# A change to a kernel

A Trainium2 kernel in raw Bass. Each change is traced through the code before it is run; then its result is given, and at the end why.

## The inputs

The reference program's inputs, by name, type and shape:

~~~text
x: float32 [4, 256, 256]
ctx_1024: float32 [4, 256, 128]
L0_attn_q_kernel: float32 [256, 2048]
L0_attn_k_kernel: float32 [256, 512]
L0_attn_v_kernel: float32 [256, 512]
L0_attn_out_kernel: float32 [2048, 256]
L0_xattn_Wq: float32 [128, 128]
L0_xattn_bq: float32 [128]
L0_xattn_Wk: float32 [128, 128]
L0_xattn_bk: float32 [128]
L0_ffn_shared_w1: float32 [2, 256, 176]
L0_ffn_shared_b1: float32 [2, 176]
L0_ffn_shared_w2: float32 [2, 176, 256]
L0_ffn_shared_b2: float32 [2, 256]
L0_ffn_routed_w1: float32 [16, 256, 176]
L0_ffn_routed_b1: float32 [16, 176]
L0_ffn_routed_w2: float32 [16, 176, 256]
L0_ffn_routed_b2: float32 [16, 256]
L0_ffn_centroids: float32 [16, 256]
L0_ffn_bias: float32 [16]
~~~

## The kernel

This version passes the check below. Parts that the changes do not touch are left out, as marked.

~~~python
from contextlib import ExitStack
import itertools
import numpy as np
import concourse.bass as bass
from concourse import mybir
F32 = mybir.dt.float32
F32R = mybir.dt.float32r
ALU = mybir.AluOpType
ACT = mybir.ActivationFunctionType
AX = mybir.AxisListType
P = 128
B, T, C = 4, 256, 256
KC = C // P
TT = T // P
NT = B * TT
H, HK, D = 16, 4, 128
G = H // HK
W = 128
SCALE = float(1.0 / np.sqrt(D))
MASKED = -1e30
CX = 128
CROSS = 2 * D + 64
NS, NR, KR, FF = 2, 16, 4, 176
NE = NS + NR
F = NE * FF
NC = -(-F // P)
LAST = F - (NC - 1) * P
UNGATED = NS * FF // P
TOP = NC - 1
UP_COLS = LAST + NR
DOWN_ROWS = LAST + NR + NS
NI = 2 * NC
AFTER = 3
EPS = 1e-5
THETA = 10000.0
N = B * T
HALF = 512
NEVER = -3e38
FAR = 3e38
I32 = mybir.dt.int32
RSQRT_BITS = 0x5F3759DF
NEWTON = 3
NEWTON_STEPS = 2 + 3 * NEWTON
SLOT_AT = {"q0": -1.25, "k0": -1, "q1": -0.75, "q2": -0.5, "q3": 1.75,
           "k1": 2.75, "q4": 4.75, "v1": 5.5, "v0": 6.5, "q5": 7.25, "q6": 7.75, "q7": 11,
           "n": 25.5, "m0": 26.5, "m1": 26.75, "y": 29.35}
WINDOW = -2.5
def in_window(at):
    w = int((at - WINDOW) // H)
    return w, at - H * w
SLOTS = sorted(SLOT_AT, key=lambda s: in_window(SLOT_AT[s])[1])
NSLOT = len(SLOTS)
LATE = [s for s in SLOTS if in_window(SLOT_AT[s])[0] == 1]
FILLS = [(turn, s) for turn in range(B + 1) for s in SLOTS if (turn if s in LATE else turn < B)]
ROPES = [s for s in SLOTS if s[0] in "kq"]
NROPE = len(ROPES)
SPLITS = [s for s in SLOTS if s[0] == "v"]
NSPLIT = len(SPLITS)
LAST_M = [s for s in SLOTS if s[0] == "m"][-1]
LAST_V = [s for s in SLOTS if s[0] == "v"][-1]
RING = 2
AHEAD = RING
WORK_AT = {
    "pe": {"score": 0, "slot": 0, "turn": 3, "values0": 7.25, "values1": 9, "out0": 9.25,
           "out1": 11},
    "act": {"next x": 11.6, "slot": 0, "exp": 0.74, "probs_hi": 3, "heads_hi0": 7.25, "heads_hi1": 9.25,
            "normed 1": 25.2, "normed 2": 28.95},
    "dve": {"slot": 0, "top": -0.5, "recip": 0.74, "probs_lo": 3, "heads_lo0": 7.25, "heads_lo1": 9,
            "residual": 22.75, "moments 1": 23, "moments 2": 26.75},
    "pool": {"next x": 11.7, "slot": 0, "normalise": 0.5, "norm 1": 22.75, "norm 2": 26.75, "keep": 28.75},
}
LATER = {"act": {"y": -0.05}, "dve": {"n": -0.5, "m0": -0.75, "m1": -0.25, "y": -0.25}}
PIECE_NAMES = ["q0", "k", "q1", "q2", "v", "q3", "o0", "o1", "o2", "o3"]
PIECE_AT = dict(zip(PIECE_NAMES, (-2.1, -2.05, -2.0, 2.2, 2.3, 5.4, 6.6, 8.1, 10.1, 12.1)))
ONCE_AT = {
# ... lines 76 to 80 left out
            "e_top 2": 2.6, "e_rsum 2": 3.3, "e_top 3": 3.55, "e_rsum 3": 4.3},
    "pool": {"x": -2.45, "e_norm 0": -0.85, "e_norm 1": 0.6, "e_norm 2": 3.3, "e_norm 3": 4.4},
}
def window_order(engine):
    events = []
    for work, lag in WORK_AT[engine].items():
        if work == "slot":
            events += [(SLOT_AT[s] + lag + LATER.get(engine, {}).get(s, 0), work, s) for s in SLOTS if engine != "pool" or s in ROPES]
        elif work in ("residual", "keep") or " " in work:
            events.append((lag, work, 0))
        elif work[-1] in "01":
            events += [(G * g + lag, work, g) for g in range(HK)]
        else:
            events += [(h + lag, work, h) for h in range(H)]
    turns = [(in_window(at)[1], in_window(at)[0], work, of) for at, work, of in events]
    assert all(window in (0, 1) for _, window, _, _ in turns), engine
    turns += [(at, "once", name, 0) for name, at in ONCE_AT[engine].items()]
    if engine in ("act", "dve"):
        turns += [(PIECE_AT[name], "once", "piece", PIECE_NAMES.index(name)) for name in PIECE_NAMES]
    return [(window, work, of) for _, window, work, of in sorted(turns, key=lambda e: e[0])]
def take_turn(engine, b, windows, doers):
    for window, work, of in window_order(engine):
        if window not in windows:
            continue
        if window == "once":
            doers["once"](work, of)
        else:
            doers[work](b - window, of)
def slot_count(b, s):
    turn = b + (s in LATE)
    if isinstance(turn, int):
        return FILLS.index((turn, s)) + 1
    return NSLOT * turn - len(LATE) + SLOTS.index(s) + 1
def freed_count(b, s):
    turn, n = b + (s in LATE), SLOTS.index(s)
    if isinstance(turn, int):
        before = [i for i, (_, other) in enumerate(FILLS[:slot_count(b, s) - 1]) if (n - SLOTS.index(other)) % 2 == 0]
        return before[-1] + 1 if before else 0
    return NSLOT * turn - len(LATE) + n - 1
def rope_count(b, s):
    return NROPE * b + ROPES.index(s) + 1
def split_count(b, s):
    return NSPLIT * b + SPLITS.index(s) + 1
def head_count(b, h):
    return H * b + h + 1 + AHEAD
def place(engine, name):
    return ORDER[engine].index(name) + 1
def pv_count(b, g, blk):
    return 2 * HK * b + 2 * g + blk + 2
def half_of(i):
    return divmod(i, NC)
def rows_of(i):
    return LAST if i % NC == TOP else P
def up_cols(c):
    return UP_COLS if c == TOP else P
def down_rows(c):
    return DOWN_ROWS if c == TOP else P
def is_top(i):
    return i % NC == TOP
def nth_up(i):
    return i - i // NC
def step_of(u):
    return u + u // (NC - 1)
NU = 2 * (NC - 1)
def split_place(c):
    return 1 if c == TOP else c + 2
def gate_count(i):
    h, c = half_of(i)
    return h * (NC - UNGATED) + c - UNGATED + 1
def gate_parts(i):
    c = i % NC
    parts, row, end = [], max(c * P, NS * FF), c * P + rows_of(i)
    while row < end:
        expert = row // FF
        stop = min(end, (expert + 1) * FF)
        parts.append((expert - NS, row - c * P, stop - c * P))
        row = stop
    return parts
def down_count(i):
    return i + 1 - (i >= NC)
NORM_TILES = ((0, 4), (4, 6), (6, 7), (7, 8))
NORM_ORDER = [("stats", 0), ("var", 0), ("shift", 0), ("stats", 1), ("var", 1), ("stats", 2), ("shift", 1),
              ("var", 2), ("stats", 3), ("var", 3), ("shift", 2), ("shift", 3)]
STORED_BY_ACT = 6
BY_DVE = (0, 1, 7)
BY_ACT = (2, 3, 4, 5, 6)
def final_count(work, g):
    count = 0
    for w, n in NORM_ORDER:
        a, z = NORM_TILES[n]
        count += {"stats": z - a, "var": z - a, "shift": 2 if n < len(NORM_TILES) - 1 else 1}[w]
        if (w, n) == (work, g):
            return count
def gates_loaded(i):
    return 16 * sum(len(gate_parts(j)) for j in range(i % 3, i + 1, 3) if j % NC >= UNGATED)
def rope_tables():
    fraction = np.arange(0, D, 2, dtype=np.float32) / np.float32(D)
    timescale = np.float32(THETA) ** fraction
    angle = np.arange(T, dtype=np.float32)[:, None] / timescale[None, :]
    cos, sin = np.cos(angle).T, np.sin(angle).T
    cos_t = np.concatenate([cos, cos], 0)
    sin_t = np.concatenate([-sin, sin], 0)
    return cos_t, sin_t
def window_mask():
    p, j = np.arange(W)[:, None], np.arange(2 * W)[None, :]
    return np.where((j >= p) & (j <= p + W), np.float32(0), np.float32(MASKED)).astype(np.float32)
def decoder_layer(nc, x, xt, cross_0, cross_1, pieces, w1, w2, small, tables_c, ident_c, out, gates_d):
    es = ExitStack()
    with es:
        def sb(name, shape, dt=F32, where=es):
            return where.enter_context(nc.sbuf_tensor(name, shape, dt))
        def sem(name):
            return es.enter_context(nc.semaphore(name))
        bank = [es.enter_context(nc.psum_tensor(f"bank{i}", [P, HALF], F32)) for i in range(8)]
# ... lines 195 to 202 left out
        bn = sb("bn", [P, TT, 6])
        var_eps = sb("var_eps", [P, TT])
        negated = sb("negated", [P, 2, TT])
        newton = sb("newton", [P, 3, TT])
        factor = sb("factor", [P, TT])
        unused = sb("unused", [P, 1])
        small_sb = sb("small_sb", [P, NC + NR])
        b1_cols, gbias_sb = small_sb[:, 0:NC], small_sb[:, NC:NC + NR]
        ntop = sb("ntop", [P, 2, 2])
        psums = sb("psums", [P, RING, 2])
        rsums = sb("rsums", [P, RING, 2])
        ln_stats = sb("ln_stats", [P, NT, 6])
        ln_mv = sb("ln_mv", [P, NT, 2])
# ... lines 216 to 219 left out
        HT = NT // 2
        SC = NR + 4
# ... lines 222 to 229 left out
        att = ExitStack()
# ... lines 231 to 239 left out
        xT_hi = sb("xT_hi", [P, KC, T], F32R, att)
        xT_lo = sb("xT_lo", [P, KC, T], F32R, att)
        tables = sb("tables", [P, 2 * HALF], F32, att)
        cos_t, sin_t, mask = tables[:, 0:T], tables[:, T:2 * T], tables[:, 2 * T:2 * T + 2 * W]
        swapped = sb("swapped", [P, 2, HALF], F32, att)
        by_cos = sb("by_cos", [P, 2, HALF], F32, att)
        by_sin = sb("by_sin", [P, 2, HALF], F32, att)
        queryT = sb("queryT", [P, 4, 2, T], F32, att)
        keyT = sb("keyT", [P, HK, T], F32, att)
        scores = sb("scores", [P, 2, 3 * W], F32, att)
        probs = sb("probs", [P, RING, 3 * W], F32, att)
        nprobs = sb("nprobs", [P, RING, 3 * W], F32, att)
        v_hi = sb("v_hi", [P, TT, HK * D], F32R, att)
# ... lines 253 to 267 left out
        cross.close()
        wo_hi = sb("wo_hi", [P, H, C], F32R, att)
        wo_lo = sb("wo_lo", [P, H, C], F32R, att)
        att.close()
        x2T_hi = sb("x2T_hi", [P, KC, N], F32R)
        x2T_lo = sb("x2T_lo", [P, KC, N], F32R)
        raw = ExitStack()
        w1_raw = sb("w1_raw", [P, KC, F + NR], F32, raw)
        w2_raw = sb("w2_raw", [P, NC, C], F32, raw)
        raw.close()
        w1_lo = sb("w1_lo", [P, KC, F + NR], F32R)
        w2_lo = sb("w2_lo", [P, NC, C], F32R)
        left = 2 * KC * (H + 2 * HK) * D + TT * C - KC * (F + NR) - NC * C
        assert 2 * KC * N == 4096 and left >= 0
        pad = sb("pad", [P, left])
        EARLY = 9
# ... lines 284 to 294 left out
        GATE_ROWS = slice(LAST, LAST + NR + NS)
        ld_ident, ld_tables, ld_res = sem("ld_ident"), sem("ld_tables"), sem("ld_res")
        ld_xt, x_hi_done, x_done = sem("ld_xt"), sem("x_hi_done"), sem("x_done")
        ld_stage = [sem(f"ld_stage{i}") for i in range(4)]
        w_hi, w_lo = sem("w_hi"), sem("w_lo")
        projected, emptied = sem("projected"), sem("emptied")
        swap_done, rope_mul, rope_add = sem("swap_done"), sem("rope_mul"), sem("rope_add")
        split_hi = sem("split_hi")
        scored, score_read = sem("scored"), sem("score_read")
        exp_done, rsum_done, norm_done = sem("exp_done"), sem("rsum_done"), sem("norm_done")
        turned, pT_hi_done, pT_done = sem("turned"), sem("pT_hi_done"), sem("pT_done")
        pv_done, oT_hi_done, oT_done = sem("pv_done"), sem("oT_hi_done"), sem("oT_done")
        attn_done, res_done = sem("attn_done"), sem("res_done")
# ... lines 308 to 328 left out
        def heads4(t, j):
            return t[:, :, j * HALF:(j + 1) * HALF]
# ... lines 331 to 334 left out
        PIECES = [by_name[name] for name in PIECE_NAMES]
        def piece_low(e, name):
            e.wait_ge(w_lo, PIECE_NAMES.index(name) + 1)
        def stage_view(n):
            return stage[:, n % 4, :].rearrange("p (k n) -> p k n", k=PIECES[n][2])
        def place_of(c):
            n = split_place(c) - 1
            return (w_early, n) if n < EARLY else (w_late, n - EARLY)
        def w1_hi(c, k):
            t, at = place_of(c)
            return t[:, at, k * P:k * P + up_cols(c)]
        def w1_hi_both(c):
            t, at = place_of(c)
            return t[:, at, 0:KC * P].rearrange("p (k f) -> p k f", k=KC)[:, :, 0:up_cols(c)]
        def w2_hi(c):
            t, at = place_of(c)
            return t[0:down_rows(c), at, KC * P:KC * P + C]
        def w1_part(w, c, k=None):
            cols = slice(c * P, c * P + up_cols(c))
            return w[:, :, cols] if k is None else w[:, k, cols]
        def w2_part(w, c):
            return w[0:down_rows(c), c, :]
        W_CHUNKS = ((0, UNGATED), (UNGATED, 8), (8, 16), (16, TOP), (TOP, NC))
        def w_group(c):
            return [g for g, (a, z) in enumerate(W_CHUNKS) if a <= c < z][0]
# ... lines 360 to 363 left out
        Y_PLACE = [(6, 0), (6, 1), (7, 0), (7, 1), (0, 0), (0, 1), (1, 0), (5, 0)]
        def y_tile(t):
            b, half = Y_PLACE[t]
            return bank[b][:, half * C:(half + 1) * C]
        def starts_bank(t):
            return Y_PLACE[t][1] == 0
        def hid_of(i):
            h, c = half_of(i)
            return top_hid[h][0:DOWN_ROWS, :] if c == TOP else hid[:, nth_up(i) % 2, :]
        def is_last(b, g, blk):
            return isinstance(b, int) and b == B - 1 and g == HK - 1 and blk == 1
        def pv_of(b, g, blk):
            return prob_bank[1] if is_last(b, g, blk) else pv_bank
        E_BANK = [6, 7, 6, 7]
# ... lines 378 to 380 left out
        def _(sp):
# ... lines 382 to 394 left out
            def load_next_x(b):
                sp.wait_ge(x_done, b + 1)
                sp.dma_start(xraw[:].rearrange("p k t -> p (k t)"),
                             xt[bass.ds(b + 1, 1)].rearrange("a p n -> p (a n)")).then_inc(ld_xt, 16)
# ... lines 399 to 410 left out
            def store_gates(h):
                sp.wait_ge(gatesT_done, h + 1)
                sp.dma_start(gates_d[h], top_hid[h][LAST:LAST + NR, :]).then_inc(gates_out, 16)
                sp.wait_ge(gates_out, 16 * (h + 1))
            def load_gates(i):
                for expert, a, z in gate_parts(i):
                    sp.dma_start(gate_rows[a:z, i % 3, :],
                                 gates_d[i // NC, expert:expert + 1, :].broadcast_to((z - a, HALF))).then_inc(ld_gates[i % 3], 16)
            def store_x(t):
                if t in BY_DVE:
                    sp.wait_ge(x3_by_dve, BY_DVE.index(t) + 1)
                else:
                    sp.wait_ge(x3_by_act, BY_ACT.index(t) + 1)
                sp.dma_start(out_v[:, t, :], res[:, t, :]).then_inc(stored, 16)
            store_gates(0)
# ... lines 426 to 444 left out
        def _(e):
            def keep_busy(n):
                for _ in range(n):
                    nc.tensor.matmul(bank[2][:], idle_rows[:, 0:P], idle_rows[:, 0:HALF], start=True, stop=True)
            def three(o, sh, sl, mh, ml, first, last, **kw):
                nc.tensor.matmul(o, sh, mh, start=first, stop=False, **kw)
                nc.tensor.matmul(o, sh, ml, start=False, stop=False, **kw)
                return nc.tensor.matmul(o, sl, mh, start=False, stop=last, **kw)
            def up_top(h):
                e.wait_ge(w1_done, split_place(TOP))
                e.wait_ge(emptied, slot_count(2 * h + 1 if h else 2, "y"))
                if h == 1:
                    e.wait_ge(oT_done, pv_count(B - 1, HK - 1, 1))
                cols = slice(h * HALF, (h + 1) * HALF)
                for k in range(KC):
                    mm = three(top_bank[h][0:UP_COLS, :], w1_hi(TOP, k), w1_part(w1_lo, TOP, k),
                               x2T_hi[:, k, cols], x2T_lo[:, k, cols], k == 0, k == KC - 1)
                mm.then_inc(top_up_done, 1)
            def turn_logits(h):
                e.wait_ge(logits_out, h + 1)
                rows = slice(LAST, LAST + NR)
                for t in range(HT):
                    mm = nc.tensor.transpose(logits[:, t * NR:(t + 1) * NR], top_hid[h][rows, t * P:(t + 1) * P],
                                             ident[rows, rows])
                mm.then_inc(routed, 1)
            def turn_gates(h):
                e.wait_ge(gates_done, h + 1)
                for t in range(HT):
                    own = gates[:, h, t * (NR + NS):t * (NR + NS) + DOWN_ROWS]
                    mm = nc.tensor.transpose(gates_bank[0:DOWN_ROWS, t * P:(t + 1) * P], own, ident[:])
                mm.then_inc(gates_turned, 1)
# ... lines 476 to 511 left out
            def down_pair(i, u):
                return down_tiles(i, (2 * u, 2 * u + 1))
            def down_tiles(i, tiles):
                h, c = half_of(i)
                n, r = down_rows(c), i % 3
                for t in tiles:
                    tok = slice(t * P, (t + 1) * P)
                    mm = three(y_tile(HT * h + t), hid_hi[0:n, r, tok], hid_lo[0:n, r, tok], w2_hi(c), w2_part(w2_lo, c),
                               c == 0 and starts_bank(HT * h + t), c == NC - 1, skip_group_check=True)
                    if c == NC - 1:
                        mm.then_inc(y_tile_done, 1)
                return mm
            def slot(b, s):
                n, kind, j = SLOTS.index(s), s[0], int(s[1:] or 0)
                o = proj_bank[n % 2]
# ... lines 527 to 556 left out
            def score(b, h):
                s = h // 2
                needed = max((f"q{s}", f"k{h // 8}"), key=ROPES.index)
                e.wait_ge(rope_add, rope_count(b, needed))
                e.wait_ge(score_read, head_count(b, h - 2))
                q = queryT[:, s % 4, h % 2, :]
                o = score_bank[h % 2]
                nc.tensor.matmul(o[:, 0:W], q[:, 0:W], keyT[:, h // G, 0:W], start=True, stop=True)
                nc.tensor.matmul(o[:, W:3 * W], q[:, W:2 * W], keyT[:, h // G, :],
                                 start=True, stop=True).then_inc(scored, 1)
            def turn(b, h):
                if isinstance(b, int) and b == 0 and h == 0:
                    e.wait_ge(ld_ident, 16)
                e.wait_ge(norm_done, head_count(b, h))
                e.wait_ge(pT_done, head_count(b, h - 2))
                for k in range(3):
                    mm = nc.tensor.transpose(prob_bank[h % 2][:, k * W:(k + 1) * W],
                                             nprobs[:, h % RING, k * W:(k + 1) * W], ident[:])
                mm.then_inc(turned, 1)
# ... lines 576 to 607 left out
            def step(mm, name):
                assert ORDER["pe"][n[0]] == name, (ORDER["pe"][n[0]], name)
                n[0] += 1
                mm.then_inc(pe, 1)
            def after(engine, name):
                e.wait_ge({'act': act, 'dve': dve}[engine], place(engine, name))
            def once(work, of):
                if work[:-2] == "cross":
                    h = int(work[-1])
# ... lines 617 to 645 left out
            doers = {"slot": slot, "score": score, "turn": turn, "once": once,
                     "values0": lambda b, g: values(b, g, 0), "values1": lambda b, g: values(b, g, 1),
                     "out0": lambda b, g: project_out(b, g, 0), "out1": lambda b, g: project_out(b, g, 1)}
            e.wait_ge(idle_set, 1)
            keep_busy(1)
            take_turn("pe", 0, (0, "once"), doers)
            with e.Fori(1, B) as b:
                take_turn("pe", b, (0, 1), doers)
            z = B - 1
            score(z, 14)
            score(z, 15)
            turn(z, 11)
            up_top(0)
# ... lines 659 to 699 left out
        def _(e):
            def piece(n):
                e.wait_ge(ld_stage[n % 4], 16 * (n // 4 + 1))
                nc.scalar.copy(PIECES[n][0], stage_view(n)).then_inc(w_hi, 1)
            def split(c):
                if c == TOP:
                    e.wait_ge(rope_add, NROPE * B)
                    e.wait_ge(projected, max(slot_count(B - 1, s) for s in SLOTS if s[0] in "kqv"))
                if split_place(c) - 1 == EARLY:
                    e.wait_ge(pv_done, pv_count(B - 1, HK - 1, 1))
                g = w_group(c)
                e.wait_ge(ld_w[g], 32)
                nc.scalar.copy(w1_hi_both(c), w1_part(w1_raw, c)).then_inc(w1_hi_done, 1)
                nc.scalar.copy(w2_hi(c), w2_part(w2_raw, c)).then_inc(w2_hi_done, 1)
            def relu(i):
                u = nth_up(i)
                e.wait_ge(z_done, u + 1)
                if u >= 2:
                    e.wait_ge(hid_done, step_of(u - 2) + 1)
                nc.scalar.activation(hid[:, u % 2, :], z_bank[u % 3][:], ACT.Relu,
                                     bias=b1_cols[:, i % NC:i % NC + 1]).then_inc(relu_done, 1)
            def top_out(h):
                e.wait_ge(top_up_done, h + 1)
                nc.scalar.copy(top_hid[h][LAST:UP_COLS, :], top_bank[h][LAST:UP_COLS, :]).then_inc(logits_out, 1)
                nc.scalar.activation(top_hid[h][0:LAST, :], top_bank[h][0:LAST, :], ACT.Relu,
                                     bias=b1_cols[0:LAST, TOP:NC]).then_inc(top_relu_done, 1)
            def hid_high(i):
                h, c = half_of(i)
                if is_top(i):
                    e.wait_ge(gatesT_done, h + 1)
                    e.wait_ge(gated, gate_count(i))
                elif c < UNGATED:
                    e.wait_ge(relu_done, nth_up(i) + 1)
                else:
                    e.wait_ge(gated, gate_count(i))
                if i >= 3:
                    e.wait_ge(y_done, down_count(i - 3))
                nc.scalar.copy(hid_hi[0:down_rows(c), i % 3, :], hid_of(i)).then_inc(hid_hi_done, 1)
            def score_exp(h):
                e.wait_ge(routed, h + 1)
                nc.scalar.activation(sig[:].rearrange("p t r -> p (t r)"), logits, ACT.Exp, scale=-1.0).then_inc(score_exp_done, 1)
            def final_std(g):
                a, o = NORM_TILES[g]
                e.wait_ge(eps_set, 1)
                e.wait_ge(final, final_count("var", g))
                nc.scalar.activation(ln_std[:, a:o], ln_mv[:, a:o, 1:2].rearrange("p t a -> p (t a)"), ACT.Sqrt,
                                     bias=ln_eps[:, 0:1]).then_inc(std_done, 1)
            def final_scale(g, tiles):
                e.wait_ge(final, final_count("shift", g))
                for t in tiles:
                    if t in BY_ACT:
                        nc.scalar.activation(res[:, t, :], y_tile(t), ACT.Identity, bias=ln_shift[:, t:t + 1],
                                             scale=ln_rstd[:, t:t + 1]).then_inc(x3_by_act, 1)
            def split_x(b):
                e.wait_ge(ld_xt, 16 * (b + 1))
                nc.scalar.copy(xT_hi[:], xraw[:]).then_inc(x_hi_done, 1)
            def slot(b, s):
                n, kind, j = SLOTS.index(s), s[0], int(s[1:] or 0)
# ... lines 758 to 761 left out
                if kind == "y":
                    e.wait_ge(w_lo, len(PIECES))
                    e.sem_inc(act_passed, 1)
                    nc.scalar.copy(x2T_hi[:, :, bass.ds(b * T, T)],
                                   o[:].rearrange("p (k t) -> p k t", k=KC)).then_inc(x2_hi_done, 1)
                elif kind == "v":
                    nc.scalar.copy(v_hi[:, j, :], o[:]).then_inc(split_hi, 1)
                else:
                    r = ROPES.index(s)
                    if not (isinstance(b, int) and b == 0 and r < 2):
                        e.wait_ge(rope_mul, rope_count(b, s) - 2)
                    half = D // 2
                    nc.scalar.copy(swapped[0:half, r % 2, :], o[half:D, :])
                    nc.scalar.copy(swapped[half:D, r % 2, :], o[0:half, :]).then_inc(swap_done, 1)
            def softmax_exp(b, h):
                u, w = h % 2, h % RING
                e.wait_ge(score_read, head_count(b, h))
                e.wait_ge(norm_done, head_count(b, h - RING))
                nc.scalar.activation(probs[:, w, 0:W], scores[:, u, 0:W], ACT.Exp, bias=ntop[:, u, 0:1],
                                     scale=-1.0, accum_out=psums[:, w, 0:1])
                nc.scalar.activation(probs[:, w, W:3 * W], scores[:, u, W:3 * W], ACT.Exp, bias=ntop[:, u, 1:2],
                                     scale=-1.0, accum_out=psums[:, w, 1:2]).then_inc(exp_done, 1)
            def normed(b, which):
                m = 2 * b + which
                e.wait_ge(newton_done, NEWTON_STEPS * (m + 1))
                e.sem_inc(act_passed, 1)
                for t in range(TT):
                    ins = nc.scalar.activation(xln[:, t, :], xln[:, t, :], ACT.Identity, bias=newton[:, 2, t:t + 1],
                                               scale=newton[:, 0, t:t + 1])
                ins.then_inc(ln_done, 1)
            def probs_hi(b, h):
                e.wait_ge(turned, head_count(b, h))
                nc.scalar.copy(pT_hi[:, (h // G) % 2, :, h % G, :],
                               prob_bank[h % 2][:, 0:3 * W].rearrange("p (k q) -> p k q", k=3)).then_inc(pT_hi_done, 1)
            def heads_hi(b, g, blk):
                e.wait_ge(pv_done, pv_count(b, g, blk))
                nc.scalar.copy(oT_hi[:, blk, :], pv_of(b, g, blk)[:]).then_inc(oT_hi_done, 1)
            n = [0]
            def step(ins, name):
                assert ORDER["act"][n[0]] == name, (ORDER["act"][n[0]], name)
                n[0] += 1
                ins.then_inc(act, 1)
            def after(name):
                e.wait_ge(pe, place("pe", name))
            def after_dve(name):
                e.wait_ge(dve, place("dve", name))
            def once(work, of):
                if work == "x":
                    split_x(0)
# ... lines 811 to 826 left out
                    after(work)
                    step(nc.scalar.copy(attT[:, c, :, :].rearrange("p k r -> p (k r)"), bank[E_BANK[c]][:]), work)
            for s in (exp_done, pT_hi_done):
                e.sem_inc(s, AHEAD)
            for s in (oT_hi_done, pv_done):
                e.sem_inc(s, 1)
            doers = {"next x": lambda b, _: split_x(b + 1), "slot": slot, "exp": softmax_exp, "probs_hi": probs_hi, "once": once,
                     "heads_hi0": lambda b, g: heads_hi(b, g, 0), "heads_hi1": lambda b, g: heads_hi(b, g, 1),
                     "normed 1": lambda b, _: normed(b, 0), "normed 2": lambda b, _: normed(b, 1)}
            take_turn("act", 0, (0, "once"), doers)
            with e.Fori(1, B - 1) as b:
                take_turn("act", b, (0, 1), doers)
            take_turn("act", B - 1, (0, 1), dict(doers, **{"next x": lambda b, _: None}))
# ... lines 840 to 897 left out
            final_scale(2, [6])
            e.wait_ge(x3_by_act, len(BY_ACT))
            e.dma_start(out_v[:, STORED_BY_ACT, :], res[:, STORED_BY_ACT, :]).then_inc(stored, 16)
        @block.vector
        def _(e):
            low = lambda o, full, hi: nc.vector.tensor_tensor(o, full, hi.bitcast(F32), ALU.subtract)
            def piece(n):
                e.wait_ge(w_hi, n + 1)
                low(PIECES[n][1], stage_view(n), PIECES[n][0]).then_inc(w_lo, 1)
            def gate(i):
                if i % NC < UNGATED:
                    return
                if is_top(i):
                    e.wait_ge(top_relu_done, half_of(i)[0] + 1)
                else:
                    e.wait_ge(relu_done, nth_up(i) + 1)
                e.wait_ge(ld_gates[i % 3], gates_loaded(i))
                rows = slice(gate_parts(i)[0][1], rows_of(i))
                own = hid_of(i)[rows, :]
                nc.vector.tensor_tensor(own, own, gate_rows[rows, i % 3, :], ALU.mult).then_inc(gated, 1)
            def hid_low(i):
                n = down_rows(i % NC)
                e.wait_ge(hid_hi_done, i + 1)
                low(hid_lo[0:n, i % 3, :], hid_of(i), hid_hi[0:n, i % 3, :]).then_inc(hid_done, 1)
            def twice(h, u):
                e.wait_ge(y_done, down_count(NC * h + u))
                e.wait_ge(kept, 2 * h + 2)
                t = HT * h + 2 * u
                if not starts_bank(t + 1):
                    pair = bank[Y_PLACE[t][0]][:]
                    ins = nc.vector.scalar_tensor_tensor(pair, res[:, t:t + 2, :].rearrange("p t c -> p (t c)"), 2.0, pair,
                                                         ALU.mult, ALU.add)
                else:
                    for v in (t, t + 1):
                        ins = nc.vector.scalar_tensor_tensor(y_tile(v), res[:, v, :], 2.0, y_tile(v), ALU.mult, ALU.add)
                ins.then_inc(twice_done, 1)
            g = [0]
            def gating_step(ins):
                g[0] += 1
                ins.then_inc(gating, 1)
            def gating_settled():
                e.wait_ge(gating, g[0])
            def sigmoid(h):
                e.wait_ge(score_exp_done, h + 1)
                gating_step(nc.vector.tensor_scalar(sig[:], sig[:], 1.0, None, ALU.add))
                gating_settled()
                gating_step(nc.vector.reciprocal(sig[:], sig[:]))
                gating_settled()
                gating_step(nc.vector.tensor_tensor(choice[:, :, 0:NR], sig[:],
                                                    gbias_sb.rearrange("p (a r) -> p a r", a=1).broadcast_to((P, HT, NR)), ALU.add))
            def best_four():
                gating_settled()
                for t in range(HT):
                    ins = nc.vector.max(best[:, t, :], choice[:, t, 0:NR])
                gating_step(ins)
                gating_settled()
                gating_step(nc.vector.memset(best[:, :, KR:8], NEVER))
                gating_settled()
                for t in range(HT):
                    ins = nc.vector.match_replace(taken[:, t, :], best[:, t, :], choice[:, t, :], -NEVER)
                gating_step(ins)
# ... lines 959 to 973 left out
            def copy_gates(h):
                e.wait_ge(gates_turned, h + 1)
                if h == 0:
                    e.wait_ge(rope_add, NROPE * B)
                nc.vector.tensor_copy(top_hid[h][GATE_ROWS, :], gates_bank[GATE_ROWS, :]).then_inc(gatesT_done, 1)
            def slot(b, s):
                n, kind, j = SLOTS.index(s), s[0], int(s[1:] or 0)
                o = proj_bank[n % 2]
                if kind == "y":
                    e.wait_ge(x2_hi_done, b + 1)
                    tokens = bass.ds(b * T, T)
                    low(x2T_lo[:, :, tokens], o[:].rearrange("p (k t) -> p k t", k=KC), x2T_hi[:, :, tokens]).then_inc(emptied, 1)
                    return
                if kind == "n":
# ... lines 988 to 994 left out
                if kind == "v":
                    e.wait_ge(split_hi, split_count(b, s))
                    low(v_lo[:, j, :], o[:], v_hi[:, j, :]).then_inc(emptied, 1)
                    return
                r = ROPES.index(s)
                if isinstance(b, int) and b == 0 and r == 0:
                    e.wait_ge(ld_tables, 16)
                e.wait_ge(swap_done, rope_count(b, s))
                if not (isinstance(b, int) and b == 0 and r < 2):
                    e.wait_ge(rope_add, rope_count(b, s) - 2)
                two = lambda a: a.rearrange("p (a t) -> p a t", a=2)
                both = lambda a: a.rearrange("p (a t) -> p a t", a=1).broadcast_to((P, 2, T))
                nc.vector.tensor_tensor(two(by_cos[:, r % 2, :]), two(o[:]), both(cos_t), ALU.mult).then_inc(emptied, 1)
                nc.vector.tensor_tensor(two(by_sin[:, r % 2, :]), two(swapped[:, r % 2, :]), both(sin_t),
                                        ALU.mult).then_inc(rope_mul, 1)
            def mask_and_top(b, h):
                u = h % 2
                e.wait_ge(scored, H * b + h + 1)
                e.wait_ge(exp_done, head_count(b, h - 2))
                e.sem_inc(dve_passed, 1)
                o = score_bank[u]
                nc.vector.tensor_tensor_reduce(scores[:, u, 0:W], o[:, 0:W], mask[:, W:2 * W], -SCALE, FAR,
                                               ALU.add, ALU.min, ntop[:, u, 0:1])
                nc.vector.tensor_tensor_reduce(scores[:, u, W:3 * W], o[:, W:3 * W], mask, -SCALE, FAR,
                                               ALU.add, ALU.min, ntop[:, u, 1:2]).then_inc(score_read, 1)
            def recip(b, h):
                e.wait_ge(exp_done, head_count(b, h))
                nc.vector.reciprocal(rsums[:, h % RING, :], psums[:, h % RING, :]).then_inc(rsum_done, 1)
            def probs_lo(b, h):
                e.wait_ge(pT_hi_done, head_count(b, h))
                g = (h // G) % 2
                low(pT_lo[:, g, :, h % G, :], prob_bank[h % 2][:, 0:3 * W].rearrange("p (k q) -> p k q", k=3),
                    pT_hi[:, g, :, h % G, :]).then_inc(pT_done, 1)
            def heads_lo(b, g, blk):
                e.wait_ge(oT_hi_done, pv_count(b, g, blk))
                low(oT_lo[:, blk, :], pv_of(b, g, blk)[:], oT_hi[:, blk, :]).then_inc(oT_done, 1)
            def residual(b, _):
                e.wait_ge(attn_done, b + 1)
                if not (isinstance(b, int) and b == 0):
                    e.wait_ge(projected, slot_count(b - 1, "y"))
                    e.wait_ge(kept, b)
                nc.vector.tensor_tensor(xln[:], attn_bank[:].rearrange("p (t c) -> p t c", t=TT),
                                        res[:, bass.ds(b * TT, TT), :], ALU.add).then_inc(res_done, 1)
            def moments_of(b, which):
                m = 2 * b + which
                if which == 0:
                    e.wait_ge(res_done, b + 2)
                else:
                    e.wait_ge(emptied, slot_count(b, LAST_M))
                e.sem_inc(dve_passed, 1)
                for t in range(TT):
                    ins = nc.vector.bn_stats(bn[:, t, :], xln[:, t, :])
                ins.then_inc(stats_done, 1)
                e.wait_ge(stats_done, m + 1)
                if which or not (isinstance(b, int) and b == 0):
                    e.wait_ge(ln_done, m)
                e.sem_inc(dve_passed, 1)
                for t in range(TT):
                    ins = nc.vector.bn_aggr(moments[:, t, :], bn[:, t, :])
                ins.then_inc(aggr_done, 1)
                e.wait_ge(aggr_done, m + 1)
                var = moments[:, :, 1:2].rearrange("p t a -> p (t a)")
                nc.vector.tensor_scalar(var_eps[:], var, EPS, 1.0, ALU.add, ALU.mult)
                nc.vector.tensor_scalar(negated[:, 1, :], moments[:, :, 0:1].rearrange("p t a -> p (t a)"), -1.0, None, ALU.mult)
                nc.vector.tensor_scalar(negated[:, 0, :], var, EPS, -0.5, ALU.add, ALU.mult).then_inc(moments_done, 1)
            n = [0]
            def step(ins, name):
                assert ORDER["dve"][n[0]] == name, (ORDER["dve"][n[0]], name)
                n[0] += 1
                ins.then_inc(dve, 1)
            def after(name):
                e.wait_ge(pe, place("pe", name))
            def after_act(name):
                e.wait_ge(act, place("act", name))
            def once(work, of):
                if work == "piece":
                    piece(of)
# ... lines 1072 to 1079 left out
                    step(nc.vector.tensor_reduce(e_ntop[:, c, :], bank[E_BANK[c]][:].rearrange("p (t s) -> p t s", t=TT),
                                                 AX.X, ALU.max, negate=True), work)
                else:
                    c = int(work[-1])
                    after_act(f"e_exp {c}")
                    step(nc.vector.reciprocal(e_rsum[:, c, :], e_sum[:, c, :]), work)
            for s in (score_read, rsum_done, pT_done):
                e.sem_inc(s, AHEAD)
            for s in (oT_done, res_done):
                e.sem_inc(s, 1)
            doers = {"slot": slot, "top": mask_and_top, "recip": recip, "probs_lo": probs_lo, "once": once,
                     "heads_lo0": lambda b, g: heads_lo(b, g, 0), "heads_lo1": lambda b, g: heads_lo(b, g, 1),
                     "residual": residual, "moments 1": lambda b, _: moments_of(b, 0),
                     "moments 2": lambda b, _: moments_of(b, 1)}
            nc.vector.memset(idle_rows[:, 0:HALF], 1.0).then_inc(idle_set, 1)
            nc.vector.memset(choice[:, :, NR:SC], NEVER)
            nc.vector.memset(ln_eps[:], EPS).then_inc(eps_set, 1)
# ... lines 1097 to 1101 left out
            f = [0]
            def final_step(ins):
                f[0] += 1
                ins.then_inc(final, 1)
            def final_stats(g):
                a, o = NORM_TILES[g]
                for t in range(a, o):
                    if t < 6:
                        e.wait_ge(y_tile_done, t - t % 2 + 2)
                    else:
                        e.wait_ge(y_tile_done, t + 1)
                    final_step(nc.vector.bn_stats(ln_stats[:, t, :], y_tile(t)))
                assert f[0] == final_count("stats", g)
            def final_var(g):
                a, o = NORM_TILES[g]
                e.wait_ge(final, final_count("stats", g))
                for t in range(a, o):
                    final_step(nc.vector.bn_aggr(ln_mv[:, t, :], ln_stats[:, t, :]))
                assert f[0] == final_count("var", g)
            def final_shift(g):
                a, o = NORM_TILES[g]
                e.wait_ge(std_done, g + 1)
                final_step(nc.vector.reciprocal(ln_rstd[:, a:o], ln_std[:, a:o]))
                e.wait_ge(final, f[0])
                if g < len(NORM_TILES) - 1:
                    final_step(nc.vector.scalar_tensor_tensor(ln_shift[:, a:o], ln_mv[:, a:o, 0:1].rearrange("p t a -> p (t a)"), -1.0,
                                                              ln_rstd[:, a:o], ALU.mult, ALU.mult))
                assert f[0] == final_count("shift", g)
            def final_norm(g):
                a, o = NORM_TILES[g]
                for t in range(a, o):
                    if t in BY_DVE:
                        nc.vector.tensor_scalar(res[:, t, :], y_tile(t), ln_mv[:, t, 0:1], ln_rstd[:, t:t + 1],
                                                ALU.subtract, ALU.mult).then_inc(x3_by_dve, 1)
            z = B - 1
            e.wait_ge(projected, max(slot_count(z, s) for s in SLOTS if s[0] in "kqv"))
# ... lines 1138 to 1208 left out
        def _(e):
            def slot(b, s):
                if s[0] not in "kq":
                    return
                r, j = ROPES.index(s), int(s[1])
                o = keyT[:, 2 * j:2 * j + 2, :] if s[0] == "k" else queryT[:, j % 4, :, :]
                e.wait_ge(rope_mul, rope_count(b, s))
                nc.gpsimd.tensor_tensor(o.rearrange("p a t -> p (a t)"), by_cos[:, r % 2, :], by_sin[:, r % 2, :],
                                        ALU.add).then_inc(rope_add, 1)
            def normalise(b, h):
                u = h % RING
                e.wait_ge(rsum_done, head_count(b, h))
                e.wait_ge(turned, head_count(b, h - RING))
                e.sem_inc(pool_passed, 1)
                nc.gpsimd.tensor_scalar(nprobs[:, u, 0:W], probs[:, u, 0:W], rsums[:, u, 0:1], 1.0, ALU.mult, ALU.mult)
                nc.gpsimd.tensor_scalar(nprobs[:, u, W:3 * W], probs[:, u, W:3 * W], rsums[:, u, 1:2], 1.0,
                                        ALU.mult, ALU.mult).then_inc(norm_done, 1)
            def up_low(c):
                e.wait_ge(w1_hi_done, split_place(c))
                nc.gpsimd.tensor_tensor(w1_part(w1_lo, c), w1_part(w1_raw, c), w1_hi_both(c).bitcast(F32),
                                        ALU.subtract).then_inc(w1_done, 1)
            def down_low(c):
                e.wait_ge(w2_hi_done, split_place(c))
                nc.gpsimd.tensor_tensor(w2_part(w2_lo, c), w2_part(w2_raw, c), w2_hi(c).bitcast(F32),
                                        ALU.subtract).then_inc(w2_done, 1)
            def split_low(c):
                up_low(c)
                down_low(c)
            def keep(b, _):
                e.wait_ge(ln_done, 2 * b + 2)
                e.sem_inc(pool_passed, 1)
                nc.gpsimd.tensor_copy(res[:, bass.ds(b * TT, TT), :], xln[:]).then_inc(kept, 1)
# ... lines 1241 to 1243 left out
                def settled(ins):
                    done[0] += 1
                    ins.then_inc(newton_done, 1)
                    e.wait_ge(newton_done, NEWTON_STEPS * m + done[0])
# ... lines 1248 to 1260 left out
            def x_low(b):
                e.wait_ge(x_hi_done, b + 1)
                nc.gpsimd.tensor_tensor(xT_lo[:], xraw[:], xT_hi[:].bitcast(F32), ALU.subtract).then_inc(x_done, 1)
            def once(work, of):
                if work == "x":
                    x_low(0)
                    return
                c = int(work[-1])
                e.wait_ge(dve, place("dve", f"e_rsum {c}"))
                for t in range(TT):
                    ins = nc.gpsimd.tensor_scalar(e_exp[:, c, t, :], e_exp[:, c, t, :], e_rsum[:, c, t:t + 1], 1.0,
                                                  ALU.mult, ALU.mult)
                ins.then_inc(e_normed, 1)
# ... lines 1274 to 1298 left out
def once_order(engine, steps):
    return [n for w in sorted(ONCE_AT[engine], key=ONCE_AT[engine].get) for n in steps.get(w, [w])]
ORDER = {
# ... lines 1302 to 1328 left out
def kernel(**inputs):
# ... lines 1330 to 1333 left out
    for name, a in laid_out(inputs).items():
        a = np.ascontiguousarray(a)
        arrays[f"in_{name}"] = a
        args.append(nc.dram_tensor(f"in_{name}", a.shape, mybir.dt.from_np(a.dtype), kind="ExternalInput").ap())
    out = nc.dram_tensor("out", (B, T, C), F32, kind="ExternalOutput").ap()
    gates_d = nc.dram_tensor("gates_d", (2, NR, HALF), F32, kind="Internal").ap()
# ... lines 1340 to 1343 left out
~~~

## The check

Each version is built for the chip and then run in the instruction-level simulator with its race detector on. The run must end, and the outputs must be finite and agree with the reference within bounds. A version can fail by a data race, a semaphore race, a deadlock, NaN or inf, wrong values, a read of memory that it has not written, or a refusal by the build. The simulator fills memory that was never written with NaN and refuses most reads of bytes that still belong to an earlier tile.

## Change 1, to the kernel above

~~~diff
--- before.py
+++ after.py
@@ -41,7 +41,7 @@
 RSQRT_BITS = 0x5F3759DF
 NEWTON = 3
 NEWTON_STEPS = 2 + 3 * NEWTON
-SLOT_AT = {"q0": -1.25, "k0": -1, "q1": -0.75, "q2": -0.5, "q3": 1.75,
+SLOT_AT = {"q0": -1.5, "k0": -1.25, "q1": -0.75, "q2": -0.5, "q3": 1.75,
            "k1": 2.75, "q4": 4.75, "v1": 5.5, "v0": 6.5, "q5": 7.25, "q6": 7.75, "q7": 11,
            "n": 25.5, "m0": 26.5, "m1": 26.75, "y": 29.35}
 WINDOW = -2.5
@@ -63,9 +63,9 @@
 WORK_AT = {
     "pe": {"score": 0, "slot": 0, "turn": 3, "values0": 7.25, "values1": 9, "out0": 9.25,
            "out1": 11},
-    "act": {"next x": 11.6, "slot": 0, "exp": 0.74, "probs_hi": 3, "heads_hi0": 7.25, "heads_hi1": 9.25,
+    "act": {"next x": 11.6, "slot": 0, "high": 1.2, "exp": 0.74, "probs_hi": 3, "heads_hi0": 7.25, "heads_hi1": 9.25,
             "normed 1": 25.2, "normed 2": 28.95},
-    "dve": {"slot": 0, "top": -0.5, "recip": 0.74, "probs_lo": 3, "heads_lo0": 7.25, "heads_lo1": 9,
+    "dve": {"slot": 0, "low": 1.0, "top": -0.5, "recip": 0.74, "probs_lo": 3, "heads_lo0": 7.25, "heads_lo1": 9,
             "residual": 22.75, "moments 1": 23, "moments 2": 26.75},
     "pool": {"next x": 11.7, "slot": 0, "normalise": 0.5, "norm 1": 22.75, "norm 2": 26.75, "keep": 28.75},
 }
@@ -84,7 +84,9 @@
 def window_order(engine):
     events = []
     for work, lag in WORK_AT[engine].items():
-        if work == "slot":
+        if work in ("high", "low"):
+            events += [(SLOT_AT[s] + lag, work, s) for s in ROPES]
+        elif work == "slot":
             events += [(SLOT_AT[s] + lag + LATER.get(engine, {}).get(s, 0), work, s) for s in SLOTS if engine != "pool" or s in ROPES]
         elif work in ("residual", "keep") or " " in work:
             events.append((lag, work, 0))
@@ -206,6 +208,7 @@
         newton = sb("newton", [P, 3, TT])
         factor = sb("factor", [P, TT])
         unused = sb("unused", [P, 1])
+        q_lo = sb("q_lo", [P, 4, 2, W], F32R)
         small_sb = sb("small_sb", [P, NC + NR])
         b1_cols, gbias_sb = small_sb[:, 0:NC], small_sb[:, NC:NC + NR]
         ntop = sb("ntop", [P, 2, 2])
@@ -243,7 +246,8 @@
         cos_t, sin_t, mask = tables[:, 0:T], tables[:, T:2 * T], tables[:, 2 * T:2 * T + 2 * W]
         swapped = sb("swapped", [P, 2, HALF], F32, att)
         by_cos = sb("by_cos", [P, 2, HALF], F32, att)
-        by_sin = sb("by_sin", [P, 2, HALF], F32, att)
+        q_hi = sb("q_hi", [P, 4, 2, W], F32R, att)
+        by_sin = swapped
         queryT = sb("queryT", [P, 4, 2, T], F32, att)
         keyT = sb("keyT", [P, HK, T], F32, att)
         scores = sb("scores", [P, 2, 3 * W], F32, att)
@@ -271,6 +275,7 @@
         att.close()
         x2T_hi = sb("x2T_hi", [P, KC, N], F32R)
         x2T_lo = sb("x2T_lo", [P, KC, N], F32R)
+        k_hi, k_lo = ([t[:, :, b * T:(b + 1) * T] for b in (B - 2, B - 1)] for t in (x2T_hi, x2T_lo))
         raw = ExitStack()
         w1_raw = sb("w1_raw", [P, KC, F + NR], F32, raw)
         w2_raw = sb("w2_raw", [P, NC, C], F32, raw)
@@ -298,6 +303,7 @@
         ld_stage = [sem(f"ld_stage{i}") for i in range(4)]
         w_hi, w_lo = sem("w_hi"), sem("w_lo")
         projected, emptied = sem("projected"), sem("emptied")
+        high_done, low_done = sem("high_done"), sem("low_done")
         swap_done, rope_mul, rope_add = sem("swap_done"), sem("rope_mul"), sem("rope_add")
         split_hi = sem("split_hi")
         scored, score_read = sem("scored"), sem("score_read")
@@ -367,6 +373,8 @@
             return bank[b][:, half * C:(half + 1) * C]
         def starts_bank(t):
             return Y_PLACE[t][1] == 0
+        def second_queries(j):
+            return queryT[:, j % 4, :, W:2 * W]
         def hid_of(i):
             h, c = half_of(i)
             return top_hid[h][0:DOWN_ROWS, :] if c == TOP else hid[:, nth_up(i) % 2, :]
@@ -562,8 +570,13 @@
                 q = queryT[:, s % 4, h % 2, :]
                 o = score_bank[h % 2]
                 nc.tensor.matmul(o[:, 0:W], q[:, 0:W], keyT[:, h // G, 0:W], start=True, stop=True)
-                nc.tensor.matmul(o[:, W:3 * W], q[:, W:2 * W], keyT[:, h // G, :],
-                                 start=True, stop=True).then_inc(scored, 1)
+                if isinstance(b, int) and b == 0:
+                    mm = nc.tensor.matmul(o[:, W:3 * W], q[:, W:2 * W], keyT[:, h // G, :], start=True, stop=True)
+                else:
+                    e.wait_ge(low_done, rope_count(b, needed))
+                    mm = three(o[:, W:3 * W], q_hi[:, s % 4, h % 2, :], q_lo[:, s % 4, h % 2, :],
+                               k_hi[h // 8][:, h // G % 2, :], k_lo[h // 8][:, h // G % 2, :], True, True)
+                mm.then_inc(scored, 1)
             def turn(b, h):
                 if isinstance(b, int) and b == 0 and h == 0:
                     e.wait_ge(ld_ident, 16)
@@ -649,6 +662,7 @@
             e.wait_ge(idle_set, 1)
             keep_busy(1)
             take_turn("pe", 0, (0, "once"), doers)
+            piece_low(e, "o3")
             with e.Fori(1, B) as b:
                 take_turn("pe", b, (0, 1), doers)
             z = B - 1
@@ -769,10 +783,21 @@
                 else:
                     r = ROPES.index(s)
                     if not (isinstance(b, int) and b == 0 and r < 2):
-                        e.wait_ge(rope_mul, rope_count(b, s) - 2)
+                        e.wait_ge(rope_add, rope_count(b, s) - 2)
                     half = D // 2
                     nc.scalar.copy(swapped[0:half, r % 2, :], o[half:D, :])
                     nc.scalar.copy(swapped[half:D, r % 2, :], o[0:half, :]).then_inc(swap_done, 1)
+            def high(b, s):
+                if isinstance(b, int) and b == 0:
+                    return
+                j = int(s[1])
+                e.wait_ge(rope_add, rope_count(b, s))
+                if s[0] == "k":
+                    e.wait_ge(w_lo, len(PIECES))
+                    ins = nc.scalar.copy(k_hi[j], keyT[:, 2 * j:2 * j + 2, :])
+                else:
+                    ins = nc.scalar.copy(q_hi[:, j % 4, :, :], second_queries(j))
+                ins.then_inc(high_done, 1)
             def softmax_exp(b, h):
                 u, w = h % 2, h % RING
                 e.wait_ge(score_read, head_count(b, h))
@@ -830,7 +855,8 @@
                 e.sem_inc(s, AHEAD)
             for s in (oT_hi_done, pv_done):
                 e.sem_inc(s, 1)
-            doers = {"next x": lambda b, _: split_x(b + 1), "slot": slot, "exp": softmax_exp, "probs_hi": probs_hi, "once": once,
+            e.sem_inc(high_done, NROPE)
+            doers = {"next x": lambda b, _: split_x(b + 1), "slot": slot, "high": high, "exp": softmax_exp, "probs_hi": probs_hi, "once": once,
                      "heads_hi0": lambda b, g: heads_hi(b, g, 0), "heads_hi1": lambda b, g: heads_hi(b, g, 1),
                      "normed 1": lambda b, _: normed(b, 0), "normed 2": lambda b, _: normed(b, 1)}
             take_turn("act", 0, (0, "once"), doers)
@@ -1017,6 +1043,16 @@
                                                ALU.add, ALU.min, ntop[:, u, 0:1])
                 nc.vector.tensor_tensor_reduce(scores[:, u, W:3 * W], o[:, W:3 * W], mask, -SCALE, FAR,
                                                ALU.add, ALU.min, ntop[:, u, 1:2]).then_inc(score_read, 1)
+            def low_parts(b, s):
+                if isinstance(b, int) and b == 0:
+                    return
+                j = int(s[1])
+                e.wait_ge(high_done, rope_count(b, s))
+                if s[0] == "k":
+                    ins = nc.vector.tensor_tensor(k_lo[j], keyT[:, 2 * j:2 * j + 2, :], k_hi[j].bitcast(F32), ALU.subtract)
+                else:
+                    ins = nc.vector.tensor_tensor(q_lo[:, j % 4, :, :], second_queries(j), q_hi[:, j % 4, :, :].bitcast(F32), ALU.subtract)
+                ins.then_inc(low_done, 1)
             def recip(b, h):
                 e.wait_ge(exp_done, head_count(b, h))
                 nc.vector.reciprocal(rsums[:, h % RING, :], psums[:, h % RING, :]).then_inc(rsum_done, 1)
@@ -1083,11 +1119,12 @@
                     c = int(work[-1])
                     after_act(f"e_exp {c}")
                     step(nc.vector.reciprocal(e_rsum[:, c, :], e_sum[:, c, :]), work)
+            e.sem_inc(low_done, NROPE)
             for s in (score_read, rsum_done, pT_done):
                 e.sem_inc(s, AHEAD)
             for s in (oT_done, res_done):
                 e.sem_inc(s, 1)
-            doers = {"slot": slot, "top": mask_and_top, "recip": recip, "probs_lo": probs_lo, "once": once,
+            doers = {"slot": slot, "low": low_parts, "top": mask_and_top, "recip": recip, "probs_lo": probs_lo, "once": once,
                      "heads_lo0": lambda b, g: heads_lo(b, g, 0), "heads_lo1": lambda b, g: heads_lo(b, g, 1),
                      "residual": residual, "moments 1": lambda b, _: moments_of(b, 0),
                      "moments 2": lambda b, _: moments_of(b, 1)}
~~~

### Trace

1. The diff, hunk by hunk.
   - `SLOT_AT`: q0 moves from -1.25 to -1.5, and k0 from -1 to -1.25.
   - `WORK_AT` and `window_order`: ACT gains "high" (lag 1.2) and DVE gains "low" (lag 1.0), one event for each of the ROPES.
   - Buffers: `q_lo` is a new permanent tile. `q_hi` takes the place of `by_sin` in the `att` stack, and `by_sin = swapped`. `k_hi` and `k_lo` are views of `x2T_hi` and `x2T_lo` at batches 2 and 3.
   - Semaphores: `high_done` and `low_done` are new, each preset by NROPE.
   - `second_queries(j)` is columns W:2W of `queryT[:, j % 4]`.
   - PE `score`: the second block is one fp32 matmul when b is the int 0, else a wait on `low_done` and `three(...)`. `piece_low(e, "o3")` precedes the loop.
   - ACT `slot` waits on `rope_add` instead of `rope_mul`. `high` and `low_parts` are the new workers, and both `doers` gain an entry.

2. Orders. With `WINDOW` at -2.5 and H = 16, the slots sort as q0 -1.5, k0 -1.25, q1, q2, q3, k1, q4, v1, v0, q5, q6, n 9.5, m0 10.5, m1 10.75, q7 11, y 13.35. ROPES is q0, k0, q1, q2, q3, k1, q4, q5, q6, q7, so NROPE = 10. "high" falls at q0 -0.3, k0 -0.05, ..., q7 12.2. "low" falls at q0 -0.5, k0 -0.25, ..., q7 12.0. All of these lie in window 0, so the window assertion holds.

3. Space and layout. `q_hi` is 4*2*128 = 1024 floats, the size `by_sin` had, so later `att` addresses stay put. `q_lo` adds 4 KiB per partition; the total cannot be formed, because several allocations are left out. `k_hi[j]` is [P, 2, 256] and matches `keyT[:, 2*j:2*j+2, :]`.

4. Does `by_sin = swapped` race? DVE multiplies in place, element by element. ACT refills `swapped[:, r % 2]` only after `e.wait_ge(rope_add, rope_count(b, s) - 2)`, so Pool has finished reading that half. Slots r = 0 and 1 of batch 0 skip the wait and have no earlier reader. That wait closes it.

5. Operand rules. ACT copies fp32 SBUF into F32R, and DVE subtracts SBUF from SBUF, as the existing split code does. `three` writes 256 columns inside one 2 KiB bank. Its first matmul uses start=True after the 0:W matmul of that bank. The Trainium skill says this clears the bank's written-bits but not its data, and nothing accumulates onto 0:W afterwards. Legal.

6. Are `q_hi` and `k_hi` overwritten too early? high(q4) refills `q_hi[:, 0]` after `rope_add` of q4, which follows PE's slot q4 at 4.75, hence scores 0 and 1. Batch 2's y lands on `k_hi[0]` at about 13.3 of trip 3, after score 7 on PE. Batch 3's y comes in the tail, after `score(z, 14)` and `score(z, 15)`. ACT's `split(TOP)` waits for `projected` of batch 3's q7. Score 11 ties with slot q7 at 11, and "score" is listed first, so it precedes that slot. TensorE matmuls complete in program order according to the Trainium skill, so these reads are finished.

7. Who writes `q_hi` and `k_hi` before PE's first read of them? `take_turn("pe", 0, (0, "once"), doers)` runs only window 0 with int b = 0, and there `score` uses the old matmul. Heads 14 and 15 are not in window 0: (14 + 2.5)//16 = 1, position -2, and head 15 is at -1. They run in `with e.Fori(1, B) as b` through `doers[work](b - window, of)`, so on the first trip the batch is b - 1 = 0 but the value is a loop expression. `isinstance(b, int) and b == 0` is then false, and the new branch is taken for batch 0.

8. That first score is (0, 14). Its s is 7 and `needed` is max(q7, k1) = q7. `e.wait_ge(low_done, rope_count(b, needed))` asks for 10*0 + 9 + 1 = 10. `e.sem_inc(low_done, NROPE)` supplies 10 without any split having been made, so the wait passes. `three` then reads `q_hi[:, 3, 0, :]`, `q_lo[:, 3, 0, :]`, `k_hi[1][:, 1, :]` and `k_lo[1][:, 1, :]`.

9. Had anything filled them? high(q7) is at 12.2, window 0. For batch 0 ACT calls it with int 0, and `if isinstance(b, int) and b == 0: return` leaves. high(k1) returns likewise, and so does `low_parts` on DVE. The next high(q7) belongs to batch 1, near the end of trip 1. No printed line writes `q_hi` or `q_lo` earlier, and a fresh `q_hi` now takes the place of `by_sin` in the `att` stack. `k_hi[1]` is part of `x2T_hi`, whose first y write to batch 3's columns comes in the tail. `slot` "y" waits for `w_lo` of all pieces before writing there, which fits bytes that earlier held staged weights. `piece_low(e, "o3")` orders the PE behind those conversions but puts no key split there. The finding is a read of unwritten `q_hi` and `q_lo`, and of `k_hi` bytes that hold something else, on every schedule.

10. Does DVE keep a workable order? In window 0, low q0 is at -0.5, top 0 is at -0.5 and low k0 is at -0.25. The tie goes to low, so the order is low q0, top 0, low k0. top(b, 0) begins `e.wait_ge(scored, H * b + h + 1)`. score(b, 0) needs max(q0, k0), which is k0, and waits `low_done` >= 10b + 2. In batch 1 that is 12. The preset 10 plus low q0 makes 11, and the twelfth increment is low k0, which stands behind top 0 in DVE's in-order queue. PE waits for DVE and DVE for PE: a deadlock at batch 1, head 0.

11. Which comes first? Score (0, 14) is at -2 on PE in trip 1, the first score of the loop. Its other waits are `rope_add` >= 10, met by batch 0's q7, and `score_read` for head 12, whose top ran at 11.5 in window 0. It executes well before score (1, 0) at 0. The cycle of step 10 is just as certain but later.

12. Other new ACT/DVE pairs. low q1 is at 0.25 against top 2 at 1.5. low q4 is at 5.75 against top 8 at 7.5. low q7 is at 12 against top 14 at -2.5 of the next trip. No further cycle appears. Left-out lines of `slot` and `once` cannot fill `q_hi`, since the diff shows every line that names it.

13. Weighing. Two certain faults stand. The earlier is the first loop trip's read of query and key splits that batch 0 never made. The later is the DVE/PE cycle over k0's low part. The forecast is a stop at the unwritten read. If the simulator lets that NaN go by unreported, the hang would be what shows.

Verdict before the run: it reads memory that it has not written, or goes out of bounds (chance of passing: 2 in 100).

### Result

The version read memory that it had not written, or went out of bounds.

~~~text
RuntimeError: Attempt to read data for sbuf tensor q_hi (id: 51) accessed memory that's uninitialized
~~~

## Trying a fix

Steps 7 to 9 found it: the message's `q_hi` (id 51) is what heads 14 and 15 of batch 0 read in the first loop trip. That trip needs a plain 0, hence peeling. Step 10's cycle needs low k0 before top 0: lag 0.7 gives -0.55 against -0.5.

~~~diff
--- before.py
+++ after.py
@@ -66,5 +66,5 @@
     "act": {"next x": 11.6, "slot": 0, "high": 1.2, "exp": 0.74, "probs_hi": 3, "heads_hi0": 7.25, "heads_hi1": 9.25,
             "normed 1": 25.2, "normed 2": 28.95},
-    "dve": {"slot": 0, "low": 1.0, "top": -0.5, "recip": 0.74, "probs_lo": 3, "heads_lo0": 7.25, "heads_lo1": 9,
+    "dve": {"slot": 0, "low": 0.7, "top": -0.5, "recip": 0.74, "probs_lo": 3, "heads_lo0": 7.25, "heads_lo1": 9,
             "residual": 22.75, "moments 1": 23, "moments 2": 26.75},
     "pool": {"next x": 11.7, "slot": 0, "normalise": 0.5, "norm 1": 22.75, "norm 2": 26.75, "keep": 28.75},
@@ -664,5 +664,6 @@
             take_turn("pe", 0, (0, "once"), doers)
             piece_low(e, "o3")
-            with e.Fori(1, B) as b:
+            take_turn("pe", 1, (0, 1), doers)
+            with e.Fori(2, B) as b:
                 take_turn("pe", b, (0, 1), doers)
             z = B - 1
~~~

Heads 14 and 15 of batch 0 now take the fp32 matmul; every later score follows its splits, and low k0 precedes top 0. ACT reaches high k0 after top 15 at -1.5, so the earlier low makes no cycle. The peeled trip uses the integer slot counts, which match. The main risk is a left-out load or `w_early` slot that overlays `q_hi` and waits only for the rope work. A pass is somewhat more likely than not. Chance of passing: 60 in 100.

The patched version passed the check.

The run confirms the pair of hunks; neither was tested alone, and the patched version was not run on a chip. The patch cures the read and keeps the splits from batch 1 on. It gives up only the loop form of PE's first trip. "the integer slot counts, which match" is true of `slot_count` for batch 1 but false of `freed_count`: for batch 1 its integer form gives q0 12 against the loop form's 11, and k0 10 against 12. The feared overlay of `q_hi` was a guess at left-out lines.

## Why change 1 failed

The deciding rule comes from the code and the message: a wait that can be satisfied by a preset alone, made by an engine before any of its waits or work, orders no write before the read behind it, so the data read must already exist or be ordered in another way. Before the change the loop value was harmless, because `score` read only `queryT` and `keyT` behind `rope_add`, which has no preset in the printed lines and whose first ten increments are Pool's real work for batch 0.

A chip would be harmed too: those scores would be built from bytes holding no split of batch 0's queries.

The trace in hindsight. The forecast was right. Steps 7 to 9 decided it. The "earlier" of step 9 holds against the reads by heads 14 and 15 of batch 0, not against the next `high` of q7: `high` of q3 in batch 1, at 2.95, writes that row of `q_hi` before the next `high` of q7 does.

What occupied `k_hi` beforehand (step 9) was an inference from the `w_lo` waits of `slot` "y" and `piece_low(e, "o3")`; the layout is left out, and the message does not touch it.

Step 3's "stay put" leaves out `q_lo`, a permanent tile that the code allocates before the `att` tiles; only the size within `att` is unchanged.

No run showed the second fault, step 10's cycle, since the read came first; it rests on the counts alone.

To carry over. When a first-iteration special case is tested by `isinstance(b, int)`, list the work of that iteration which a software pipeline issues inside the loop, and check that each piece still takes the special case, or that every preset count it waits on stands for data already written or a buffer already free.
